# A change to a kernel

A Trainium2 kernel in raw Bass. Each change is traced through the code before it is run; then its result is given, and at the end why.

## The inputs

From the reference program:

~~~python
kernel_name = 'mk_perceiver_d2_seqx_r8_9b854c'
~~~

The reference program's inputs, by name, type and shape:

~~~text
x: float32 [128, 32, 128]
ctx_1024: float32 [128, 257, 128]
mask_1x1xSxS2_fk0: float32 [1, 1, 32, 257]
mask_BxS2_bk0: bool [128, 257]
L0_attn_w_qkv: float32 [128, 3072]
L0_attn_w_out: float32 [1024, 128]
L0_attn_b_out: float32 [128]
L0_ffn_ln1_weight: float32 [128]
L0_ffn_ln1_bias: float32 [128]
L0_ffn_ln2_weight: float32 [128]
L0_ffn_ln2_bias: float32 [128]
L0_ffn_qkv_weight: float32 [192, 128]
L0_ffn_proj_weight: float32 [128, 128]
L0_ffn_router_weight: float32 [128, 8]
L0_ffn_moe_w1: float32 [8, 128, 256]
L0_ffn_moe_w2: float32 [8, 256, 128]
L1_xattn_Wq: float32 [128, 128]
L1_xattn_Wk: float32 [128, 128]
L1_xattn_Wv: float32 [128, 128]
L1_xattn_Wo: float32 [128, 128]
L1_attn_norm_w: float32 [128]
L1_attn_Wq: float32 [128, 1024]
L1_attn_Wkv: float32 [128, 1024]
L1_attn_Wout: float32 [512, 128]
L1_attn_q_gamma: float32 [16, 64]
L1_attn_k_gamma: float32 [8, 64]
L1_ffn_w1s: float32 [128, 512]
L1_ffn_w2s: float32 [128, 512]
L1_ffn_w3s: float32 [512, 128]
L1_ffn_W1: float32 [8, 128, 512]
L1_ffn_W2: float32 [8, 128, 512]
L1_ffn_W3: float32 [8, 512, 128]
L1_ffn_Wg: float32 [128, 8]
~~~

## The kernel

This version passes the check below. Parts that the changes do not touch are left out, as marked.

~~~python
from contextlib import ExitStack
import numpy as np
import concourse.bass as bass
from concourse import mybir
ALU = mybir.AluOpType
ACT = mybir.ActivationFunctionType
F32 = mybir.dt.float32
U8 = mybir.dt.uint8
U32 = mybir.dt.uint32
AX = mybir.AxisListType.X
P = 128
B, S, D = 128, 32, 128
NT = B * S // P
BT = P // S
# ... lines 15 to 19 left out
ST = NT + 8
# ... lines 21 to 23 left out
def steps(eng, n, body, ways=2):
# ... lines 25 to 31 left out
def wait(eng, sem, value):
    if isinstance(value, int) and value <= 0:
        return
    eng.wait_ge(sem, value)
def wait_apart(eng, sem, value):
    wait(eng, sem, value)
    if not isinstance(value, int):
        eng.wait_ge(sem, 1)
def ts(t, w):
    return bass.ds(t * w, w)
# ... lines 42 to 44 left out
        def _(sp):
            for s in sems:
                sp.sem_clear(s)
class Core:
    def __init__(self, nc, ctx):
        self.semaphore = lambda name: ctx.enter_context(nc.semaphore(name))
def warm_up(pe, k, bank, n):
    for _ in range(n):
# ... lines 53 to 63 left out
        block = ctx.enter_context(nc.Block())
# ... lines 65 to 96 left out
        block = ctx.enter_context(nc.Block())
        @block.sync
        def _(sp):
            sp.dma_start(k.X[:, :, :], x.rearrange("(t b) s h -> (b s) t h", b=BT)).then_inc(xl, 16)
            for dst, src in consts:
                sp.dma_start(dst, src).then_inc(cl, 16)
            sp.wait_ge(cl, 16 * len(consts))
# ... lines 104 to 113 left out
        def sb(name, shape, dt=F32):
            return ctx.enter_context(nc.sbuf_tensor("glu_" + name, shape, dt))
        sems = []
        def sem(name):
            sems.append(ctx.enter_context(nc.semaphore("glu_" + name)))
            return sems[-1]
        WAYS = 4
# ... lines 121 to 123 left out
        xT = [sb(f"xT{i}", [P, P]) for i in range(2)]
        ge = [sb(f"gelu{i}", [P, JZ]) for i in range(2)]
        gh = [sb(f"gh{i}", [P, JZ]) for i in range(2)]
        gT = [sb(f"gh_T{i}", [JC, NJ * P]) for i in range(2)]
        pX, pG, pY, pH = k.bank[0], k.bank[5], k.bank[6], k.bank[7]
        pC = k.bank[1:5]
        landed = [sem(f"ctx_landed{i}") for i in range(WAYS)]
        normed = sem("x_normed")
        turned = sem("x_transposed")
        xt_ready = sem("xT_copied")
# ... lines 134 to 138 left out
        g_turned = sem("gh_transposed")
        gt_ready = sem("gh_T_copied")
        y_ready = sem("y_ready")
        added = sem("residual_chain")
        next_loaded = sem("next_weights_loaded")
        ctx.callback(clear_semaphores, nc, sems)
        block = ctx.enter_context(nc.Block())
        @block.sync
        def _(sp):
            def load(t, slot):
                sp.dma_start(cN[slot][:, :, :, :], ctxN[t]).then_inc(landed[slot], 16)
# ... lines 150 to 172 left out
            def transpose(t, slot):
                pe.wait_ge(normed, t + 1)
                wait(pe, xt_ready, t)
                pe.transpose(pX[:, 0:P], xn[slot % 2][:, :], k.ident[:, :]).then_inc(turned, 1)
# ... lines 177 to 239 left out
            def g_copy(t, slot):
                act.wait_ge(g_turned, t + 1)
                wait(act, y_ready, t - 1)
                act.activation(gT[slot % 2][:, :], pG[0:JC, 0:NJ * P], ACT.Copy).then_inc(gt_ready, 1)
# ... lines 244 to 270 left out
            def gate(t, slot):
                dve.wait_ge(ge_ready, t + 1)
                wait(dve, g_turned, t - 1)
                dve.tensor_tensor(gh[slot % 2][:, :], ge[slot % 2][:, :], pH[:, 0:JZ], ALU.mult).then_inc(gh_ready, 1)
            def add(t, slot):
                dve.wait_ge(y_ready, t + 1)
                residual_tile(dve, k, t, pY[:, 0:D], added, 2 * t)
# ... lines 278 to 296 left out
def spread(ap, n):
    return ap.unsqueeze(2).broadcast_to([ap.shape[0], ap.shape[1], n])
# ... lines 299 to 305 left out
        def sb(name, shape, dt=F32):
            return ctx.enter_context(nc.sbuf_tensor("lin_" + name, shape, dt))
        sems = []
        def sem(name):
            sems.append(ctx.enter_context(nc.semaphore("lin_" + name)))
            return sems[-1]
        xn = [sb(f"xn{i}", [P, D]) for i in range(2)]
        xT = [sb(f"xT{i}", [P, P]) for i in range(2)]
# ... lines 314 to 327 left out
        pB = k.bank[4:8]
        OC, MC = slice(0, P), slice(P, 2 * P)
        pA, pX, pY = pB[0:2], pB[2], pB[3]
        next_loaded = sem("next_weights_loaded")
        normed = sem("x_normed")
        turned = sem("x_transposed")
        xt_ready = sem("xT_copied")
# ... lines 335 to 342 left out
        a_made, a_copied = sem("A_made"), sem("A_copied")
        o_made, o_copied = sem("o_made"), sem("o_copied")
        y_made, pe_waited = sem("y_made"), sem("pe_waited")
        added = sem("residual_chain")
        ctx.callback(clear_semaphores, nc, sems)
        block = ctx.enter_context(nc.Block())
        @block.sync
        def _(sp):
            for dst, src in ahead:
                sp.dma_start(dst, src).then_inc(next_loaded, 16)
            sp.wait_ge(next_loaded, 16 * len(ahead))
# ... lines 354 to 445 left out
            def x_copy(t, slot):
                act.wait_ge(turned, t + 1)
                wait(act, v_made, 2 * (t - 2) + 2)
                act.activation(xT[slot][:, :], pX[:, MC], ACT.Copy).then_inc(xt_ready, 1)
# ... lines 450 to 521 left out
            def add(t):
                dve.wait_ge(y_made, t + 1)
                dve.wait_ge(biased, t + 1)
                residual_tile(dve, k, t, pY[:, MC], added, 2 * t)
# ... lines 526 to 568 left out
def stage_clamped_attention(nc, k, w_q, w_kv, wo, gam, nw, mask, slots, ahead):
# ... lines 570 to 575 left out
    with ExitStack() as ctx:
        def sb(name, shape, dt=F32):
            return ctx.enter_context(nc.sbuf_tensor("gqa_" + name, shape, dt))
        sems = []
        def sem(name):
            sems.append(ctx.enter_context(nc.semaphore("gqa_" + name)))
            return sems[-1]
# ... lines 583 to 586 left out
        xT = [sb(f"xT{i}", [P, P]) for i in range(2)]
# ... lines 588 to 609 left out
        normed, turned, xt_ready = sem("x_normed"), sem("x_transposed"), sem("xT_copied")
# ... lines 611 to 616 left out
        ot_made, ot_copied, y_made = sem("o_transposed"), sem("oT_copied"), sem("y_made")
        added = sem("residual_chain")
# ... lines 619 to 622 left out
        block = ctx.enter_context(nc.Block())
# ... lines 624 to 742 left out
        def _(act):
            def x_copy(t, slot):
                act.wait_ge(turned, t + 1)
                wait(act, kv_made, 2 * (t - 2) + 2)
                act.activation(xT[slot][:, :], pKV[1][:, 0:P], ACT.Copy, scale=nw[:, 0:1]).then_inc(xt_ready, 1)
# ... lines 748 to 865 left out
            def add(t):
                dve.wait_ge(y_made, t + 1)
                residual_tile(dve, k, t, pQ[0][:, 0:D], added, 2 * t)
# ... lines 869 to 910 left out
def stage_norm_transpose(nc, k, name, src, rows, wb=None, wr=None, hidden=False):
    with ExitStack() as ctx:
        def sb(nm, shape, dt=F32):
            return ctx.enter_context(nc.sbuf_tensor(f"{name}_{nm}", shape, dt))
        def sem(nm):
            return k.semaphore(f"{name}_{nm}")
        pT, pL = k.bank[0:3], k.bank[3]
        normed, turned, copied, kept = sem("normed"), sem("transposed"), sem("copied"), sem("hidden_kept")
        rstd = k.MS if hidden else k.RSTD
        l_made, l_copied = sem("logits_made"), sem("logits_copied")
        block = ctx.enter_context(nc.Block())
# ... lines 922 to 955 left out
def stage_batch_attention(nc, k, w_q, w_k, w_v, hdiag, cadd):
# ... lines 957 to 959 left out
    with ExitStack() as ctx:
        def sb(name, shape, dt=F32):
            return ctx.enter_context(nc.sbuf_tensor("bat_" + name, shape, dt))
        sems = []
        def sem(name):
            sems.append(ctx.enter_context(nc.semaphore("bat_" + name)))
            return sems[-1]
# ... lines 967 to 976 left out
        pS, pT, pO, pF = k.bank[0:4], k.bank[4:6], k.bank[6], k.bank[7]
# ... lines 978 to 980 left out
        ones_set, scaled = sem("ones_set"), sem("head_diag_scaled")
# ... lines 982 to 988 left out
        block = ctx.enter_context(nc.Block())
# ... lines 990 to 1177 left out
def stage_projection(nc, k, w):
    with ExitStack() as ctx:
        def sb(name, shape, dt=F32):
            return ctx.enter_context(nc.sbuf_tensor("prj_" + name, shape, dt))
        def sem(name):
            return k.semaphore("prj_" + name)
        at = [sb(f"o_T{i}", [P, P]) for i in range(2)]
        pY = k.bank[0:2]
        staged, made, chain, summed = (sem(n) for n in (
            "o_staged", "made", "chain", "x_summed"))
        block = ctx.enter_context(nc.Block())
        @block.scalar
        def _(act):
            def body(t, slot, first, last):
                wait_apart(act, made, t - 1)
                act.activation(at[slot][:, :], k.AT[:, t, :], ACT.Copy).then_inc(staged, 1)
            steps(act, NT, body)
        @block.tensor
        def _(pe):
            def body(t, slot, first, last):
                pe.wait_ge(staged, t + 1)
                wait(pe, chain, 2 * (t - 2) + 1)
                pe.matmul(pY[slot][:, 0:D], at[slot][:, :], w[:, :], start=True, stop=True).then_inc(made, 1)
            steps(pe, NT, body)
# ... lines 1202 to 1210 left out
        def _(pool):
            def body(t, slot, first, last):
                wait_apart(pool, chain, 2 * t + 1)
                pool.tensor_tensor(k.X[:, t, :], k.X[:, t, :], k.HID[:, t, :], ALU.add).then_inc(summed, 1)
            steps(pool, NT, body)
# ... lines 1216 to 1220 left out
def stage_route_two(nc, k, low, down):
    E = 8
    CAP = -(-(B * S * 2 * 5) // (E * 4))
    with ExitStack() as ctx:
        def sb(name, shape, dt=F32):
            return ctx.enter_context(nc.sbuf_tensor("top2_" + name, shape, dt))
        def sem(name):
            return k.semaphore("top2_" + name)
        ones = sb("ones", [P, P])
        top, top2, tot = sb("top", [P, NT]), sb("top2", [P, NT]), sb("total", [P, NT])
        pr, tmp, oh, sel = (sb(n, [P, NT, E]) for n in ("probs", "tmp", "onehot", "selected"))
        acc = [sb(f"prefix{i}", [P, NT, E]) for i in range(2)]
        pR, pC = k.bank[0], k.bank[1]
        ones_set, chain, exped, sel_ready, ranked = (sem(n) for n in (
            "ones_set", "chain", "exp_done", "selected_ready", "ranks_made"))
        shifted = sem("shifted")
        block = ctx.enter_context(nc.Block())
        @block.gpsimd
        def _(pool):
            pool.memset(ones[:, :], 1.0).then_inc(ones_set, 1)
        @block.scalar
        def _(act):
            act.wait_ge(shifted, 1)
            act.activation(pr[:, :, :], pr[:, :, :], ACT.Exp).then_inc(exped, 1)
        @block.tensor
        def _(pe):
            pe.wait_ge(ones_set, 1)
            pe.wait_ge(sel_ready, 1)
            pe.matmul(pR[:, 0:NT * E], low[:, :], sel[:, :, :], start=True, stop=True)
            pe.matmul(pC[:, 0:NT * E], ones[:, :], sel[:, :, :], start=True, stop=True).then_inc(ranked, 1)
        @block.vector
        def _(dve):
            count = [0]
            def link(ins):
                ins.then_inc(chain, 1)
                count[0] += 1
                dve.wait_ge(chain, count[0])
            link(dve.tensor_reduce(top[:, :], k.LG[:, :, :], AX, ALU.max))
            dve.tensor_tensor(pr[:, :, :], k.LG[:, :, :], spread(top[:, :], E), ALU.subtract).then_inc(shifted, 1)
# ... lines 1260 to 1271 left out
            dve.tensor_tensor(sel[:, :, :], sel[:, :, :], oh[:, :, :], ALU.add).then_inc(sel_ready, 1)
            dve.wait_ge(sel_ready, 1)
# ... lines 1274 to 1276 left out
            dve.wait_ge(ranked, 1)
# ... lines 1278 to 1289 left out
def stage_experts_two(nc, k, w1, w2):
    E, F = 8, 256
    NF = F // P
    TB = 4
    NB = NT // TB
    with ExitStack() as ctx:
        def sb(name, shape, dt=F32):
            return ctx.enter_context(nc.sbuf_tensor("moe_" + name, shape, dt))
        sems = []
        def sem(name):
            sems.append(ctx.enter_context(nc.semaphore("moe_" + name)))
            return sems[-1]
        ge = [sb(f"gelu{i}", [P, NF, TB * P]) for i in range(2)]
        pH = (k.bank[0:2], k.bank[2:4])
        pY = k.bank[4:6]
        h_made, gelued, y_made, added, stats = (sem(n) for n in ("h_made", "gelu_done", "y_made", "added", "stats"))
        ctx.callback(clear_semaphores, nc, sems)
        block = ctx.enter_context(nc.Block())
# ... lines 1308 to 1313 left out
        def _(pe):
            def h(b, e):
                n = E * b + e
                wait(pe, gelued, NF * (n - 1))
                for c in range(NF):
                    pe.matmul(pH[e % 2][c][:, :], w1[:, e, c * P:(c + 1) * P], k.LT[:, ts(b, TB), :],
                              start=True, stop=True).then_inc(h_made, 1)
            def y(n, e):
                pe.wait_ge(gelued, NF * n + NF)
                wait(pe, added, TB * (n - 1))
# ... lines 1324 to 1327 left out
                m.then_inc(y_made, 1)
# ... lines 1329 to 1337 left out
        def _(act):
            def body(b, first, last):
                for e in range(E):
                    n = E * b + e
                    wait(act, y_made, n - 1)
                    for c in range(NF):
                        act.wait_ge(h_made, NF * n + c + 1)
                        act.activation(ge[e % 2][:, c, :], pH[e % 2][c][:, :], ACT.Gelu_apprx_tanh)\
                            .then_inc(gelued, 1)
            blocks(act, body)
        @block.vector
        def _(dve):
            def body(b, first, last):
                for e in range(E):
                    n = E * b + e
                    dve.wait_ge(y_made, n + 1)
                    for i in range(TB):
                        t = b * TB + i
                        if e:
                            dve.wait_ge(added, TB * n - TB + i + 1)
                        dve.scalar_tensor_tensor(out=k.X[:, t, :], in0=pY[e % 2][:, i * D:(i + 1) * D],
                                                 scalar=k.COMB[:, t, e:e + 1], in1=k.X[:, t, :],
                                                 op0=ALU.mult, op1=ALU.add).then_inc(added, 1)
                wait_apart(dve, added, TB * (E * b + E))
# ... lines 1362 to 1394 stand in the diff
            def link(ins):
# ... lines 1396 to 1404 stand in the diff
            link(dve.tensor_copy(acc[0][:, :, :], in_tile))
            d, a = 1, 0
            while d < NT:
# ... lines 1408 to 1413 stand in the diff
            link(dve.tensor_reduce(ends[0][:, :], full[:, :, :], AX, ALU.add))
            link(dve.tensor_copy(need[:, :], ends[0][:, :]))
            d, n = 1, 0
            while d < E:
# ... lines 1418 to 1427 stand in the diff
            link(dve.tensor_tensor(tmp[:, :, :], tmp[:, :, :], ahead, ALU.add))
            link(dve.tensor_tensor(tmp[:, :, :], tmp[:, :, :], need[:, :].unsqueeze(1).broadcast_to([P, NT, E]),
# ... lines 1430 to 1668 stand in the diff
    with ExitStack() as ctx:
        def sb(name, shape, dt=F32):
            return ctx.enter_context(nc.sbuf_tensor("xat_" + name, shape, dt))
        sems = []
        def sem(name):
            sems.append(ctx.enter_context(nc.semaphore("xat_" + name)))
            return sems[-1]
        wq, wqr, wk, wv, wo, qtab, cosk, sink, hdiag, mask = preloaded
        woh = sb("w_out_of_head", [P, QH, P])
# ... lines 1678 to 1681 left out
        xT = [sb(f"xT{i}", [P, P]) for i in range(2)]
# ... lines 1683 to 1702 left out
        landed = [sem("ctx_landed0"), sem("ctx_landed1")]
        pad_landed = [sem("pad_landed0"), sem("pad_landed1")]
        normed, turned, xt_ready = sem("x_normed"), sem("x_transposed"), sem("xT_copied")
        q_made, q_mult, q_sum, q_spread = (sem(n) for n in ("q_made", "q_multiplied", "q_rotated", "q_spread"))
        kept, ck_ready, mkept, padded, mb_ready, negated = (sem(n) for n in (
# ... lines 1708 to 1713 left out
        y_made, added = sem("y_made"), sem("residual_chain")
        dve_waited, pool_waited = sem("dve_waited"), sem("pool_waited")
        ctx.callback(clear_semaphores, nc, sems)
        block = ctx.enter_context(nc.Block())
# ... lines 1718 to 1722 left out
        def half(t, slot):
            return t // 2 if isinstance(t, int) else (t - slot) // 2
        @block.sync
        def _(sp):
            def load(t, slot, first, last):
                wait(sp, kept, t - 1)
                wait(sp, padded, t - 1)
                sp.dma_start(pad[slot][:, :, :], d["xat_pad"][t].partition_broadcast(P)).then_inc(pad_landed[slot], 16)
                wait(sp, v_made, BT * (t - 1))
                wait(sp, ck_ready, t - 1)
                sp.dma_start(cT[slot][:, :, :], d["ctxT"][t]).then_inc(landed[slot], 16)
            steps(sp, NT, load)
            for dst, src in ahead:
                sp.dma_start(dst, src).then_inc(next_loaded, 16)
            sp.wait_ge(next_loaded, 16 * len(ahead))
# ... lines 1738 to 1873 left out
        def _(act):
            def x_copy(t, slot, at):
                act.wait_ge(turned, t + 1)
                wait(act, q_made, t - 1)
                act.activation(xT[slot][:, :], unit_bank(*at)[:, 0:P], ACT.Copy).then_inc(xt_ready, 1)
# ... lines 1879 to 2021 left out
            def add(t, at):
                dve.wait_ge(y_made, t + 1)
                residual_tile(dve, k, t, unit_bank(*at)[:, 0:P], added, 2 * t)
# ... lines 2025 to 2073 left out
def build(nc, a, out):
    with ExitStack() as ctx:
        k = Core(nc, ctx)
        def sb(name, shape, dt=F32):
            return ctx.enter_context(nc.sbuf_tensor(name, shape, dt))
        k.psum = ctx.enter_context(nc.psum_tensor("bank", [P, 8, 512], F32))
        k.bank = [k.psum[:, i, :] for i in range(8)]
        k.X = sb("X", [P, NT, D])
# ... lines 2082 to 2088 left out
        k.ident = sb("ident", [P, P])
# ... lines 2090 to 2093 left out
        low, down = sb("earlier_rows", [P, P]), sb("countdown", [P, 8])
        load_phase(nc, k, a["x"], [(k.ident[:, :], a["ident"])])
        with ExitStack() as early:
            def eb(name, shape):
                return early.enter_context(nc.sbuf_tensor(name, shape, F32))
# ... lines 2099 to 2123 left out
            with ExitStack() as moe:
                k.HID = moe.enter_context(nc.sbuf_tensor("hidden", [P, NT, D], F32))
                k.LT = moe.enter_context(nc.sbuf_tensor("ln_T", [P, NT, P], F32))
                k.AT = moe.enter_context(nc.sbuf_tensor("attn_T", [P, NT, P], F32))
                deviation_phase(nc, k, "ln3", twice=True)
                stage_norm_transpose(nc, k, "ln3b", k.X, k.AT, ln_b, hidden=True)
                stage_batch_attention(nc, k, *bat)
                stage_projection(nc, k, wproj)
                deviation_phase(nc, k, "ln3c")
                stage_norm_transpose(nc, k, "ln3d", k.HID, k.AT, ln_d, router)
                stage_route_two(nc, k, low, down)
                stage_experts_two(nc, k, *moe_w)
            deviation_phase(nc, k, "ln4")
            stage_cross_attention(nc, k, a, xat, for_clamped)
# ... lines 2138 to 2158 stand in the diff
    o["ident"] = np.eye(P, dtype=np.float32)
    ctx = np.zeros((B, JP, D), np.float32)
    ctx[:, :J] = g["ctx_1024"]
    o["ctxT"] = ctx.reshape(NT, BT, JP, D).transpose(0, 3, 1, 2)
    ctx_rows = np.zeros((NT, JR, BT, NJ, D), np.float32)
    ctx_rows[:, :JC] = ctx.reshape(NT, BT, NJ, JC, D).transpose(0, 3, 1, 2, 4)
    o["ctxN"] = ctx_rows
    row = np.arange(P)
    o["lin_wqkv"] = g["L0_attn_w_qkv"].reshape(D, 3, 2, 512)
# ... lines 2168 to 2182 left out
    o["bat_wproj"] = g["L0_ffn_proj_weight"].T
    o["bat_head_diag"] = ((row[:, None] % 32) // 8 == np.arange(4)[None]).astype(np.float32)
    o["bat_causal"] = np.where(row[:, None] >= row[None], 0.0, -1e30).astype(np.float32)
    o["moe_ln1"] = np.stack([g["L0_ffn_ln1_weight"], g["L0_ffn_ln1_bias"]], 1)
    o["moe_ln2"] = np.stack([g["L0_ffn_ln2_weight"], g["L0_ffn_ln2_bias"]], 1)
    o["moe_router"] = g["L0_ffn_router_weight"]
    o["earlier"] = (row[:, None] < row[None]).astype(np.float32)
    o["countdown"] = np.tile(np.arange(8, 0, -1, dtype=np.float32), (P, 1))
    o["moe_w1"] = g["L0_ffn_moe_w1"].transpose(1, 0, 2)
# ... lines 2192 to 2199 stand in the diff
    swap = np.arange(P) ^ 1
    m = g["L1_xattn_Wq"].T
    o["xat_wq"], o["xat_wq_rot"] = m, m[:, swap]
    o["xat_wk"], o["xat_wv"], o["xat_wo"] = g["L1_xattn_Wk"].T, g["L1_xattn_Wv"].T, g["L1_xattn_Wo"].T
    inv = (1.0 / 10000.0 ** (np.arange(0, 8, 2, dtype=np.float32) / 8)).astype(np.float32)
    angle = np.arange(J, dtype=np.float32)[:, None] * np.concatenate([inv, inv])[None]
    sign = np.where(np.arange(8) % 2, 1.0, -1.0)
    cos, sin = np.tile(np.cos(angle).T, (16, 1)), np.tile((np.sin(angle) * sign).T, (16, 1))
    o["xat_cos_k"], o["xat_sin_k"] = cos.astype(np.float32), sin[swap].astype(np.float32)
# ... lines 2209 to 2230 left out
~~~

## The check

Each version is built for the chip and then run in the instruction-level simulator with its race detector on. The run must end, and the outputs must be finite and agree with the reference within bounds. A version can fail by a data race, a semaphore race, a deadlock, NaN or inf, wrong values, a read of memory that it has not written, or a refusal by the build. The simulator fills memory that was never written with NaN and refuses most reads of bytes that still belong to an earlier tile.

## Change 1, to the kernel above

~~~diff
--- before.py
+++ after.py
@@ -1362,33 +1362,191 @@
                 for i in range(TB):
                     dve.bn_stats(k.BNS[:, b * TB + i, :], k.X[:, b * TB + i, :]).then_inc(stats, 1)
             blocks(dve, body)
-def stage_route_one(nc, k, low, down, at):
-    E = 8
+def stage_routed_experts(nc, k, low, down, at, shared, w12, w3, rows, results, out):
+    E, F = 8, 512
+    NF = F // P
+    TB = 4
+    NB, FIRST = NT // TB, 6
+    WAYS = 4
+    GROUPS = ((0, 8), (8, 16), (16, 24), (24, 28), (28, 32))
+    v1, v2, v3 = shared
     with ExitStack() as ctx:
         def sb(name, shape, dt=F32):
-            return ctx.enter_context(nc.sbuf_tensor("top1_" + name, shape, dt))
+            return ctx.enter_context(nc.sbuf_tensor(name, shape, dt))
+        sems = []
         def sem(name):
-            return k.semaphore("top1_" + name)
-        ones = sb("ones", [P, P])
-        sel, tmp = sb("selected", [P, NT, E]), sb("tmp", [P, NT, E])
-        acc = [sb(f"prefix{i}", [P, NT, E]) for i in range(2)]
-        top = sb("top", [P, NT])
-        need, full = sb("tokens_of", [P, E]), sb("tiles_compared", [P, E, NT])
-        ends = [sb(f"ends{i}", [P, E]) for i in range(2)]
-        past, te = sb("tiles_past", [P, ST, E]), sb("tile_expert", [P, ST])
-        pR, pC = k.bank[0], k.bank[1]
-        chain, ones_set, sel_ready, ranked = (sem(n) for n in (
-            "chain", "ones_set", "selected_ready", "ranks_made"))
+            sems.append(ctx.enter_context(nc.semaphore("last_" + name)))
+            return sems[-1]
+        ones = sb("top_ones", [P, P])
+        sel, tmp = sb("top_selected", [P, NT, E]), sb("top_tmp", [P, NT, E])
+        acc = [sb(f"top_prefix{i}", [P, NT, E]) for i in range(2)]
+        top = sb("top_top", [P, NT])
+        need, full = sb("top_tokens_of", [P, E]), sb("top_tiles_compared", [P, E, NT])
+        ends = [sb(f"top_ends{i}", [P, E]) for i in range(2)]
+        past, te = sb("top_tiles_past", [P, ST, E]), sb("top_tile_expert", [P, ST])
+        sa = [sb(f"glx_gelu{i}", [P, TB * P]) for i in range(2)]
+        sg = [sb(f"glx_gh{i}", [P, TB * P]) for i in range(2)]
+        xr = [sb(f"slt_rows{i}", [P, D]) for i in range(WAYS)]
+        xT = [sb(f"slt_xT{i}", [P, P]) for i in range(2)]
+        ta = [sb(f"slt_gelu{i}", [P, F]) for i in range(2)]
+        tg = [sb(f"slt_gh_T{i}", [P, F]) for i in range(2)]
+        we = [sb(f"slt_w{i}", [P, 2, F]) for i in range(2)]
+        yo = [sb(f"slt_y{i}", [P, D]) for i in range(2)]
+        pA, pB, pSY, pT = k.bank[0:2], k.bank[2:4], k.bank[4:6], k.bank[4:6]
+        pR, pC, pY = k.bank[6], k.bank[7], k.bank[6:8]
+        chain, ones_set, sel_ready, ranked, slots_known = (sem(n) for n in (
+            "chain", "ones_set", "selected_ready", "ranks_made", "slots_known"))
+        a_made, b_made, gelued, gated, sy_made, added = (sem(n) for n in (
+            "a_made", "b_made", "gelu_done", "gated", "shared_y_made", "shared_added"))
+        scattered, summed, kept = sem("rows_scattered"), sem("results_added"), sem("out_stored")
+        gathered = [sem(f"gathered{g}") for g in range(len(GROUPS))]
+        landed = [sem(f"rows_landed{i}") for i in range(WAYS)]
+        stored = [sem(f"y_stored{i}") for i in range(2)]
+        turned, xt_ready, picked, h_made, t_gelued, t_gated, y_made, y_copied = (sem(n) for n in (
+            "x_transposed", "xT_copied", "weights_picked", "h_made", "tile_gelu_done", "tile_gated", "y_made", "y_copied"))
+        ctx.callback(clear_semaphores, nc, sems)
         block = ctx.enter_context(nc.Block())
+        @block.sync
+        def _(sp):
+            def load(t, slot):
+                sp.dma_start(xr[slot][:, :], rows[ts(t, P), :]).then_inc(landed[slot], 16)
+            sp.wait_ge(scattered, 16 * NT)
+            for t in range(WAYS):
+                load(t, t)
+            with sp.Fori(0, ST // WAYS - 1) as i:
+                for w in range(WAYS):
+                    sp.wait_ge(turned, WAYS * i + w + 1)
+                    load(WAYS * i + w + WAYS, w)
+            rows_of = out.rearrange("(t b) s h -> (b s) t h", b=BT)
+            for g, (lo, hi) in enumerate(GROUPS):
+                sp.wait_ge(summed, g + 1)
+                sp.dma_start(rows_of[:, lo:hi, :], k.X[:, lo:hi, :]).then_inc(kept, 16)
+            sp.wait_ge(kept, 16 * len(GROUPS))
         @block.gpsimd
         def _(pool):
             pool.memset(ones[:, :], 1.0).then_inc(ones_set, 1)
+            pool.wait_ge(slots_known, 1)
+            for t in range(NT):
+                pool.indirect_dma_start(rows, bass.IndirectOffsetOnAxis(k.SLOT[:, t:t + 1], 0), k.XN[:, t, :],
+                                        None).then_inc(scattered, 16)
+            pool.wait_ge(scattered, 16 * NT)
+            with pool.Fori(0, ST // 2) as i:
+                for w in range(2):
+                    wait_apart(pool, y_copied, 2 * i + w + 1)
+                    pool.dma_start(results[ts(2 * i + w, P), :], yo[w][:, :]).then_inc(stored[w], 16)
+            pool.wait_ge(stored[0], 8 * ST)
+            pool.wait_ge(stored[1], 8 * ST)
+            for g, (lo, hi) in enumerate(GROUPS):
+                for t in range(lo, hi):
+                    pool.indirect_dma_start(k.XN[:, t, :], None, results,
+                                            bass.IndirectOffsetOnAxis(k.SLOT[:, t:t + 1], 0)).then_inc(gathered[g], 16)
         @block.tensor
         def _(pe):
-            pe.wait_ge(ones_set, 1)
-            pe.wait_ge(sel_ready, 1)
-            pe.matmul(pR[:, 0:NT * E], low[:, :], sel[:, :, :], start=True, stop=True)
-            pe.matmul(pC[:, 0:NT * E], ones[:, :], sel[:, :, :], start=True, stop=True).then_inc(ranked, 1)
+            def ab(b, c):
+                n = b * NF + c
+                x = k.LT[:, ts(b, TB), :]
+                wait(pe, gated, n - 1)
+                pe.matmul(pA[c % 2][:, :], v1[:, c * P:(c + 1) * P], x, start=True, stop=True).then_inc(a_made, 1)
+                pe.matmul(pB[c % 2][:, :], v2[:, c * P:(c + 1) * P], x, start=True, stop=True).then_inc(b_made, 1)
+            def shared_y(b, c):
+                pe.wait_ge(gated, b * NF + c + 1)
+                if c == 0:
+                    wait(pe, added, TB * (b - 1))
+                for i in range(TB):
+                    m = pe.matmul(pSY[b % 2][:, i * D:(i + 1) * D], sg[c % 2][:, i * P:(i + 1) * P], v3[:, c, :],
+                                  start=(c == 0 and i == 0), stop=(c == NF - 1 and i == TB - 1),
+                                  skip_group_check=True)
+                m.then_inc(sy_made, 1)
+            def ranks():
+                pe.wait_ge(ones_set, 1)
+                pe.wait_ge(sel_ready, 1)
+                pe.matmul(pR[:, 0:NT * E], low[:, :], sel[:, :, :], start=True, stop=True)
+                pe.matmul(pC[:, 0:NT * E], ones[:, :], sel[:, :, :], start=True, stop=True).then_inc(ranked, 1)
+            def transpose(t, slot):
+                pe.wait_ge(landed[slot], 16 * (t // WAYS + 1) if isinstance(t, int) else
+                           16 * ((t - slot) // WAYS + 1))
+                wait(pe, xt_ready, t - 1)
+                pe.transpose(pT[slot % 2][:, 0:P], xr[slot][:, :], k.ident[:, :]).then_inc(turned, 1)
+            def h(t, slot):
+                pe.wait_ge(xt_ready, t + 1)
+                pe.wait_ge(picked, t + 1)
+                wait(pe, t_gated, t - 1)
+                for half, bank in enumerate((pA, pB)):
+                    for c in range(NF):
+                        m = pe.matmul(bank[slot % 2][:, c * P:(c + 1) * P], we[slot % 2][:, half, c * P:(c + 1) * P],
+                                      xT[slot % 2][:, :], start=True, stop=True)
+                    m.then_inc(h_made, 1)
+            def y(t, slot):
+                e = pe.value_load(k.TE[0:1, ts(t, 1)], min_val=0, max_val=E - 1)
+                pe.wait_ge(t_gated, t + 1)
+                wait(pe, y_copied, t - 1)
+                for c in range(NF):
+                    m = pe.matmul(pY[slot % 2][:, 0:D], tg[slot % 2][:, c * P:(c + 1) * P],
+                                  w3[:, bass.ds(e * F + c * D, D)], start=(c == 0), stop=(c == NF - 1))
+                m.then_inc(y_made, 1)
+            def body(t, slot, first, last):
+                if first:
+                    transpose(t, slot)
+                if not last:
+                    transpose(t + 1, (slot + 1) % WAYS)
+                h(t, slot)
+                if not first:
+                    y(t - 1, (slot - 1) % WAYS)
+                if last:
+                    y(t, slot)
+            for b in range(FIRST):
+                for c in range(NF):
+                    ab(b, c)
+                    if c:
+                        shared_y(b, c - 1)
+                    elif b:
+                        shared_y(b - 1, NF - 1)
+                    if b == 0 and c == 0:
+                        ranks()
+            shared_y(FIRST - 1, NF - 1)
+            pe.wait_ge(added, TB * FIRST)
+            pe.wait_ge(slots_known, 1)
+            steps(pe, ST, body, WAYS)
+            for b in range(FIRST, NB):
+                for c in range(NF):
+                    ab(b, c)
+                    if c:
+                        shared_y(b, c - 1)
+                    elif b > FIRST:
+                        shared_y(b - 1, NF - 1)
+            shared_y(NB - 1, NF - 1)
+        @block.scalar
+        def _(act):
+            def shared_gelu(n, slot):
+                act.wait_ge(a_made, n + 1)
+                wait(act, gated, n - 1)
+                act.activation(sa[slot][:, :], pA[slot][:, :], ACT.Gelu).then_inc(gelued, 1)
+            def x_copy(t, slot):
+                act.wait_ge(turned, t + 1)
+                wait(act, h_made, 2 * (t - 1))
+                act.activation(xT[slot % 2][:, :], pT[slot % 2][:, 0:P], ACT.Copy).then_inc(xt_ready, 1)
+            def y_copy(t, slot):
+                act.wait_ge(y_made, t + 1)
+                half = t // 2 if isinstance(t, int) else (t - slot % 2) // 2
+                wait(act, stored[slot % 2], 16 * half)
+                act.activation(yo[slot % 2][:, :], pY[slot % 2][:, 0:D], ACT.Copy).then_inc(y_copied, 1)
+            def body(t, slot, first, last):
+                if first:
+                    x_copy(t, slot)
+                if not last:
+                    x_copy(t + 1, (slot + 1) % WAYS)
+                act.wait_ge(h_made, 2 * t + 1)
+                wait(act, t_gated, t - 1)
+                act.activation(ta[slot % 2][:, :], pA[slot % 2][:, :], ACT.Gelu).then_inc(t_gelued, 1)
+                if not first:
+                    y_copy(t - 1, (slot - 1) % WAYS)
+                if last:
+                    y_copy(t, slot)
+            for n in range(NF * FIRST):
+                shared_gelu(n, n % 2)
+            steps(act, ST, body, WAYS)
+            for n in range(NF * FIRST, NF * NB):
+                shared_gelu(n, n % 2)
         @block.vector
         def _(dve):
             count = [0]
@@ -1396,9 +1554,39 @@
                 ins.then_inc(chain, 1)
                 count[0] += 1
                 dve.wait_ge(chain, count[0])
+            def gate(b, c):
+                n = b * NF + c
+                dve.wait_ge(gelued, n + 1)
+                dve.wait_ge(b_made, n + 1)
+                wait(dve, sy_made, n - 1)
+                dve.tensor_tensor(sg[c % 2][:, :], sa[c % 2][:, :], pB[c % 2][:, :], ALU.mult).then_inc(gated, 1)
+            def add(b):
+                dve.wait_ge(sy_made, NF * b + NF)
+                dve.tensor_tensor(k.X[:, ts(b, TB), :], k.X[:, ts(b, TB), :],
+                                  pSY[b % 2][:, :].rearrange("p (i d) -> p i d", d=D), ALU.add).then_inc(added, TB)
+            def sum_results(g, lo, hi):
+                dve.wait_ge(gathered[g], 16 * (hi - lo))
+                dve.wait_ge(added, hi)
+                dve.tensor_tensor(k.X[:, lo:hi, :], k.X[:, lo:hi, :], k.XN[:, lo:hi, :], ALU.add).then_inc(summed, 1)
+            def pick(t, slot):
+                e = dve.value_load(k.TE[0:1, ts(t, 1)], min_val=0, max_val=E - 1)
+                wait(dve, h_made, 2 * (t - 1))
+                dve.tensor_copy(we[slot % 2][:, :, :], w12[:, ts(e, 2), :]).then_inc(picked, 1)
+            def body(t, slot, first, last):
+                if first:
+                    dve.wait_ge(slots_known, 1)
+                    pick(t, slot)
+                if not last:
+                    pick(t + 1, (slot + 1) % WAYS)
+                dve.wait_ge(t_gelued, t + 1)
+                dve.wait_ge(h_made, 2 * t + 2)
+                wait(dve, y_made, t - 1)
+                dve.tensor_tensor(tg[slot % 2][:, :], ta[slot % 2][:, :], pB[slot % 2][:, :],
+                                  ALU.mult).then_inc(t_gated, 1)
             link(dve.tensor_reduce(top[:, :], k.LG[:, :, :], AX, ALU.max))
             first_of(dve, link, tmp[:, :, :], sel[:, :, :], k.LG[:, :, :], top[:, :], down[:, :])
             dve.sem_inc(sel_ready, 1)
+            gate(0, 0)
             dve.wait_ge(ranked, 1)
             in_tile = pC[:, 0:NT * E].rearrange("p (t e) -> p t e", e=E)
             ahead = pR[:, 0:NT * E].rearrange("p (t e) -> p t e", e=E)
@@ -1408,6 +1596,7 @@
                 link(dve.tensor_copy(acc[1 - a][:, 0:d, :], acc[a][:, 0:d, :]))
                 link(dve.tensor_tensor(acc[1 - a][:, d:, :], acc[a][:, d:, :], acc[a][:, 0:NT - d, :], ALU.add))
                 d, a = 2 * d, 1 - a
+            gate(0, 1)
             link(dve.tensor_scalar(need[:, :], acc[a][:, NT - 1, :], 1.0 / P, None, ALU.mult))
             link(dve.tensor_tensor(full[:, :, :], spread(need[:, :], NT),
                                    at[:, 0:NT].unsqueeze(1).broadcast_to([P, E, NT]), ALU.is_gt))
@@ -1418,10 +1607,7 @@
                 link(dve.tensor_copy(ends[1 - n][:, 0:d], ends[n][:, 0:d]))
                 link(dve.tensor_tensor(ends[1 - n][:, d:], ends[n][:, d:], ends[n][:, 0:E - d], ALU.add))
                 d, n = 2 * d, 1 - n
-            link(dve.tensor_tensor(past[:, :, :], ends[n][:, :].unsqueeze(1).broadcast_to([P, ST, E]),
-                                   spread(at[:, :], E), ALU.is_le))
-            link(dve.tensor_reduce(te[:, :], past[:, :, :], AX, ALU.add))
-            link(dve.tensor_scalar(k.TE[:, :], te[:, :], float(E - 1), None, ALU.min))
+            gate(0, 2)
             link(dve.tensor_tensor(need[:, :], ends[n][:, :], need[:, :], ALU.subtract))
             link(dve.tensor_scalar(need[:, :], need[:, :], float(P), None, ALU.mult))
             link(dve.tensor_tensor(tmp[:, :, :], acc[a][:, :, :], in_tile, ALU.subtract))
@@ -1430,239 +1616,27 @@
                                    ALU.add))
             link(dve.tensor_tensor(tmp[:, :, :], tmp[:, :, :], sel[:, :, :], ALU.mult))
             link(dve.tensor_reduce(top[:, :], tmp[:, :, :], AX, ALU.add))
-            link(dve.tensor_copy(k.SLOT[:, :], top[:, :]))
-def stage_shared_expert(nc, k, part, shared, rows, out=None):
-    F = 512
-    NF = F // P
-    TB = 4
-    NB = NT // TB // 2
-    GROUP = NT // 4
-    w1, w2, w3 = shared
-    with ExitStack() as ctx:
-        def sb(name, shape, dt=F32):
-            return ctx.enter_context(nc.sbuf_tensor(f"glx{part}_" + name, shape, dt))
-        sems = []
-        def sem(name):
-            sems.append(ctx.enter_context(nc.semaphore(f"glx{part}_" + name)))
-            return sems[-1]
-        ga = [sb(f"gelu{i}", [P, TB * P]) for i in range(2)]
-        gh = [sb(f"gh{i}", [P, TB * P]) for i in range(2)]
-        pA, pB, pY = k.bank[0:2], k.bank[2:4], k.bank[4:6]
-        a_made, b_made, gelued, gated, y_made, added = (sem(n) for n in (
-            "a_made", "b_made", "gelu_done", "gated", "y_made", "added"))
-        scattered, summed, stored = sem("rows_scattered"), sem("results_added"), sem("out_stored")
-        gathered = [sem(f"gathered{g}") for g in range(4)]
-        ctx.callback(clear_semaphores, nc, sems)
-        block = ctx.enter_context(nc.Block())
-        @block.sync
-        def _(sp):
-            if part:
-                rows_of = out.rearrange("(t b) s h -> (b s) t h", b=BT)
-                for g in range(4):
-                    r = slice(GROUP * g, GROUP * g + GROUP)
-                    sp.wait_ge(summed, g + 1)
-                    sp.dma_start(rows_of[:, r, :], k.X[:, r, :]).then_inc(stored, 16)
-                sp.wait_ge(stored, 64)
-        @block.gpsimd
-        def _(pool):
-            if part == 0:
-                for t in range(NT):
-                    pool.indirect_dma_start(rows, bass.IndirectOffsetOnAxis(k.SLOT[:, t:t + 1], 0), k.XN[:, t, :],
-                                            None).then_inc(scattered, 16)
-                pool.wait_ge(scattered, 16 * NT)
-            else:
-                for t in range(NT):
-                    pool.indirect_dma_start(k.XN[:, t, :], None, rows,
-                                            bass.IndirectOffsetOnAxis(k.SLOT[:, t:t + 1], 0))\
-                        .then_inc(gathered[t // GROUP], 16)
-        @block.tensor
-        def _(pe):
-            def ab(b, c):
-                n = b * NF + c
-                x = k.LT[:, TB * (NB * part + b):TB * (NB * part + b) + TB, :]
-                wait(pe, gated, n - 1)
-                pe.matmul(pA[c % 2][:, :], w1[:, c * P:(c + 1) * P], x, start=True, stop=True).then_inc(a_made, 1)
-                pe.matmul(pB[c % 2][:, :], w2[:, c * P:(c + 1) * P], x, start=True, stop=True).then_inc(b_made, 1)
-            def y(b, c):
-                pe.wait_ge(gated, b * NF + c + 1)
-                if c == 0:
-                    wait(pe, added, TB * (b - 1))
-                for i in range(TB):
-                    m = pe.matmul(pY[b % 2][:, i * D:(i + 1) * D], gh[c % 2][:, i * P:(i + 1) * P], w3[:, c, :],
-                                  start=(c == 0 and i == 0), stop=(c == NF - 1 and i == TB - 1),
-                                  skip_group_check=True)
-                m.then_inc(y_made, 1)
-            for b in range(NB):
-                for c in range(NF):
-                    ab(b, c)
-                    if c:
-                        y(b, c - 1)
-                    elif b:
-                        y(b - 1, NF - 1)
-            y(NB - 1, NF - 1)
-        @block.scalar
-        def _(act):
-            for n in range(NB * NF):
-                act.wait_ge(a_made, n + 1)
-                wait(act, gated, n - 1)
-                act.activation(ga[n % 2][:, :], pA[n % 2][:, :], ACT.Gelu).then_inc(gelued, 1)
-        @block.vector
-        def _(dve):
-            def gate(b, c):
-                n = b * NF + c
-                dve.wait_ge(gelued, n + 1)
-                dve.wait_ge(b_made, n + 1)
-                wait(dve, y_made, n - 1)
-                dve.tensor_tensor(gh[c % 2][:, :], ga[c % 2][:, :], pB[c % 2][:, :], ALU.mult).then_inc(gated, 1)
-            def add(b):
-                t = TB * (NB * part + b)
-                dve.wait_ge(y_made, NF * b + NF)
-                dve.tensor_tensor(k.X[:, t:t + TB, :], k.X[:, t:t + TB, :],
-                                  pY[b % 2][:, :].rearrange("p (i d) -> p i d", d=D), ALU.add).then_inc(added, TB)
-            def results(g):
-                r = slice(GROUP * g, GROUP * g + GROUP)
-                dve.wait_ge(gathered[g], 16 * GROUP)
-                dve.wait_ge(added, TB * min(NB, max(0, 2 * g - 2)))
-                dve.tensor_tensor(k.X[:, r, :], k.X[:, r, :], k.XN[:, r, :], ALU.add).then_inc(summed, 1)
-            for b in range(NB):
+            link(dve.tensor_tensor(past[:, :, :], ends[n][:, :].unsqueeze(1).broadcast_to([P, ST, E]),
+                                   spread(at[:, :], E), ALU.is_le))
+            link(dve.tensor_reduce(te[:, :], past[:, :, :], AX, ALU.add))
+            link(dve.tensor_scalar(k.TE[:, :], te[:, :], float(E - 1), None, ALU.min))
+            dve.tensor_copy(k.SLOT[:, :], top[:, :]).then_inc(slots_known, 1)
+            gate(0, 3)
+            for b in range(1, FIRST):
                 for c in range(NF):
                     gate(b, c)
-                    if c == 1 and b:
+                    if c == 1:
                         add(b - 1)
-                    if c == 2 and b and part:
-                        results(b - 1)
+            add(FIRST - 1)
+            steps(dve, ST, body, WAYS)
+            for b in range(FIRST, NB):
+                for c in range(NF):
+                    gate(b, c)
+                    if c == 1 and b > FIRST:
+                        add(b - 1)
             add(NB - 1)
-            if part:
-                results(3)
-def stage_slot_tiles(nc, k, w1, w2, w3, xs, ys):
-    F = 512
-    NF = F // P
-    WAYS = 4
-    with ExitStack() as ctx:
-        def sb(name, shape, dt=F32):
-            return ctx.enter_context(nc.sbuf_tensor("slt_" + name, shape, dt))
-        sems = []
-        def sem(name):
-            sems.append(ctx.enter_context(nc.semaphore("slt_" + name)))
-            return sems[-1]
-        xr = [sb(f"rows{i}", [P, D]) for i in range(WAYS)]
-        xT = [sb(f"xT{i}", [P, P]) for i in range(2)]
-        ga, gh, gT = ([sb(f"{n}{i}", [P, F]) for i in range(2)] for n in ("gelu", "gh", "gh_T"))
-        yo = [sb(f"y{i}", [P, D]) for i in range(2)]
-        pT, pA, pB, pG, pY = k.bank[0:2], k.bank[2:4], k.bank[4:6], k.bank[6], k.bank[7]
-        landed = [sem(f"rows_landed{i}") for i in range(WAYS)]
-        stored = [sem(f"y_stored{i}") for i in range(2)]
-        turned, xt_ready, h_made, gelued, gated, g_turned, g_ready, y_made, y_copied = (sem(n) for n in (
-            "x_transposed", "xT_copied", "h_made", "gelu_done", "gated", "gh_transposed", "gh_T_copied",
-            "y_made", "y_copied"))
-        ctx.callback(clear_semaphores, nc, sems)
-        block = ctx.enter_context(nc.Block())
-        @block.sync
-        def _(sp):
-            def load(t, slot):
-                sp.dma_start(xr[slot][:, :], xs[ts(t, P), :]).then_inc(landed[slot], 16)
-            for t in range(WAYS):
-                load(t, t)
-            with sp.Fori(0, ST // WAYS - 1) as i:
-                for w in range(WAYS):
-                    sp.wait_ge(turned, WAYS * i + w + 1)
-                    load(WAYS * i + w + WAYS, w)
-        @block.gpsimd
-        def _(pool):
-            with pool.Fori(0, ST // 2) as i:
-                for w in range(2):
-                    wait_apart(pool, y_copied, 2 * i + w + 1)
-                    pool.dma_start(ys[ts(2 * i + w, P), :], yo[w][:, :]).then_inc(stored[w], 16)
-            pool.wait_ge(stored[0], 8 * ST)
-            pool.wait_ge(stored[1], 8 * ST)
-        @block.tensor
-        def _(pe):
-            def expert(t):
-                return pe.value_load(k.TE[0:1, ts(t, 1)], min_val=0, max_val=7)
-            def transpose(t, slot):
-                pe.wait_ge(landed[slot], 16 * (t // WAYS + 1) if isinstance(t, int) else
-                           16 * ((t - slot) // WAYS + 1))
-                wait(pe, xt_ready, t - 1)
-                pe.transpose(pT[slot % 2][:, 0:P], xr[slot][:, :], k.ident[:, :]).then_inc(turned, 1)
-            def h(t, slot):
-                e = expert(t)
-                pe.wait_ge(xt_ready, t + 1)
-                wait(pe, gated, t - 1)
-                pe.matmul(pA[slot % 2][:, :], xT[slot % 2][:, :], w1[:, ts(e, F)], start=True,
-                          stop=True).then_inc(h_made, 1)
-                pe.matmul(pB[slot % 2][:, :], xT[slot % 2][:, :], w2[:, ts(e, F)], start=True,
-                          stop=True).then_inc(h_made, 1)
-            def g_transpose(t, slot):
-                pe.wait_ge(gated, t + 1)
-                wait(pe, g_ready, t)
-                for c in range(NF):
-                    m = pe.transpose(pG[:, c * P:(c + 1) * P], gh[slot % 2][:, c * P:(c + 1) * P], k.ident[:, :])
-                m.then_inc(g_turned, 1)
-            def y(t, slot):
-                e = expert(t)
-                pe.wait_ge(g_ready, t + 1)
-                wait(pe, y_copied, t)
-                for c in range(NF):
-                    m = pe.matmul(pY[:, 0:D], gT[slot % 2][:, c * P:(c + 1) * P], w3[:, bass.ds(e * F + c * D, D)],
-                                  start=(c == 0), stop=(c == NF - 1))
-                m.then_inc(y_made, 1)
-            def body(t, slot, first, last):
-                if first:
-                    transpose(t, slot)
-                if not last:
-                    transpose(t + 1, (slot + 1) % WAYS)
-                h(t, slot)
-                if not isinstance(t, int) or t >= 2:
-                    y(t - 2, (slot - 2) % WAYS)
-                if not first:
-                    g_transpose(t - 1, (slot - 1) % WAYS)
-                if last:
-                    y(t - 1, (slot - 1) % WAYS)
-                    g_transpose(t, slot)
-                    y(t, slot)
-            steps(pe, ST, body, WAYS)
-        @block.scalar
-        def _(act):
-            def x_copy(t, slot):
-                act.wait_ge(turned, t + 1)
-                wait(act, h_made, 2 * (t - 1))
-                act.activation(xT[slot % 2][:, :], pT[slot % 2][:, 0:P], ACT.Copy).then_inc(xt_ready, 1)
-            def y_copy(t, slot):
-                act.wait_ge(y_made, t + 1)
-                half = t // 2 if isinstance(t, int) else (t - slot % 2) // 2
-                wait(act, stored[slot % 2], 16 * half)
-                act.activation(yo[slot % 2][:, :], pY[:, 0:D], ACT.Copy).then_inc(y_copied, 1)
-            def body(t, slot, first, last):
-                if first:
-                    x_copy(t, slot)
-                if not last:
-                    x_copy(t + 1, (slot + 1) % WAYS)
-                act.wait_ge(h_made, 2 * t + 1)
-                wait(act, gated, t - 1)
-                act.activation(ga[slot % 2][:, :], pA[slot % 2][:, :], ACT.Gelu).then_inc(gelued, 1)
-                if not isinstance(t, int) or t >= 2:
-                    y_copy(t - 2, (slot - 2) % WAYS)
-                if last:
-                    y_copy(t - 1, (slot - 1) % WAYS)
-                    y_copy(t, slot)
-            steps(act, ST, body, WAYS)
-        @block.vector
-        def _(dve):
-            def g_copy(t, slot):
-                dve.wait_ge(g_turned, t + 1)
-                wait(dve, y_made, t - 1)
-                dve.tensor_copy(gT[slot % 2][:, :], pG[:, :]).then_inc(g_ready, 1)
-            def body(t, slot, first, last):
-                dve.wait_ge(gelued, t + 1)
-                dve.wait_ge(h_made, 2 * t + 2)
-                wait(dve, g_turned, t - 1)
-                dve.tensor_tensor(gh[slot % 2][:, :], ga[slot % 2][:, :], pB[slot % 2][:, :],
-                                  ALU.mult).then_inc(gated, 1)
-                if not first:
-                    g_copy(t - 1, (slot - 1) % WAYS)
-                if last:
-                    g_copy(t, slot)
-            steps(dve, ST, body, WAYS)
+            for g, (lo, hi) in enumerate(GROUPS):
+                sum_results(g, lo, hi)
 def stage_cross_attention(nc, k, d, preloaded, ahead):
     G, QH, HD = 4, 4, 8
     PADDED = 1e9
@@ -2138,21 +2112,18 @@
         k.SLOT = sb("slot_of_token", [P, NT], U32)
         k.TE = sb("expert_of_tile", [P, ST], U32)
         counts, router = sb("counts", [P, ST]), sb("glx_router", [P, 8])
-        w1, w2, w3 = (sb(f"expert_w{i}", [P, 8 * 512]) for i in (1, 2, 3))
+        w12, w3 = sb("expert_w12", [P, 16, 512]), sb("expert_w3", [P, 8 * 512])
         shared = [sb("shared_w1", [P, 512]), sb("shared_w2", [P, 512]), sb("shared_w3", [P, 4, D])]
         for_last = [(counts[:, :], a["counts"]), (router[:, :], a["glx_router"]),
                     (shared[0][:, :], a["glx_shared1"][0]), (shared[1][:, :], a["glx_shared2"][0]),
                     (shared[2][:, :, :], a["glx_shared3"][0]),
-                    (w1[:, :], a["glx_w1"]), (w2[:, :], a["glx_w2"]), (w3[:, :], a["glx_w3"])]
+                    (w12[:, :, :], a["glx_w12"]), (w3[:, :], a["glx_w3"])]
         deviation_phase(nc, k, "ln5", rms=True)
         stage_clamped_attention(nc, k, *gqa, a["slot_rows"], for_last)
         k.LT, k.XN = sb("ln6_T", [P, NT, P]), sb("rows_normed", [P, NT, D])
         deviation_phase(nc, k, "ln6")
         stage_norm_transpose(nc, k, "ln6a", k.X, k.XN, wr=router)
-        stage_route_one(nc, k, low, down, counts)
-        stage_shared_expert(nc, k, 0, shared, a["slot_rows"])
-        stage_slot_tiles(nc, k, w1, w2, w3, a["slot_rows"], a["slot_results"])
-        stage_shared_expert(nc, k, 1, shared, a["slot_results"], out)
+        stage_routed_experts(nc, k, low, down, counts, shared, w12, w3, a["slot_rows"], a["slot_results"], out)
 def layouts(i):
     g = {n: np.ascontiguousarray(v) for n, v in i.items()}
     o = {"x": g["x"]}
@@ -2192,8 +2163,7 @@
     o["moe_w2"] = g["L0_ffn_moe_w2"].reshape(8, 2, P, D).transpose(2, 0, 1, 3)
     o["counts"] = np.tile(np.arange(ST, dtype=np.float32), (P, 1))
     o["glx_router"] = g["L1_ffn_Wg"]
-    o["glx_w1"] = g["L1_ffn_W1"].transpose(1, 0, 2).reshape(P, -1)
-    o["glx_w2"] = g["L1_ffn_W2"].transpose(1, 0, 2).reshape(P, -1)
+    o["glx_w12"] = np.stack([g["L1_ffn_W1"], g["L1_ffn_W2"]], 1).transpose(2, 0, 1, 3).reshape(P, 16, 512)
     o["glx_w3"] = g["L1_ffn_W3"].reshape(8, 4, P, D).transpose(2, 0, 1, 3).reshape(P, -1)
     o["glx_shared1"], o["glx_shared2"] = g["L1_ffn_w1s"][None], g["L1_ffn_w2s"][None]
     o["glx_shared3"] = g["L1_ffn_w3s"].reshape(1, 4, P, D).transpose(0, 2, 1, 3)
~~~

### Trace

1. The diff, in order.
- The last four stages become one, `stage_routed_experts`. It has about forty SBUF tensors, sems `last_*`, and banks pA 0-1, pB 2-3, pSY and pT both 4-5, pR 6, pC 7, pY 6-7.
- sync: `load` after `scattered`, then `out` in five GROUPS. gpsimd: memset, scatters, result stores, gathers.
- tensor: shared blocks 0-5 with `ranks()` inside, 40 slot tiles, shared blocks 6-7. The hidden layer is now made transposed, from `we`.
- scalar: the same three phases.
- vector: `gate`, `add`, `sum_results`, `pick`; the routing chain is interleaved with gates; `past`/`te`/`TE` move later; SLOT's copy signals `slots_known`.
- build: `w12` [P,16,512] replaces w1 and w2. layouts: `glx_w12`.

2. Start-up order: can PE and DVE block each other? PE issues ab(0,0), then `ranks()`, waiting `sel_ready` 1. DVE makes sel, does `sem_inc(sel_ready, 1)` after linked work, then gate(0,0) needs gelued 1 and b_made 1. Both come from ab(0,0), which precedes ranks. gate(0,1) needs ab(0,1), whose wait value is 0. gate(0,2) needs gelued 3 and sy_made 1; ab(0,2) waits gated 1, and shared_y(0,0) waits gated 1. gate(0,3) needs sy_made 2, and shared_y(0,1) waits gated 2. No cycle.

3. Shared pipeline, n=b*4+c. `sg[c%2]` is rewritten by gate n after `sy_made` n-1, the count after shared_y n-2, its last reader. `sa` waits `gated` n-1, as do pA and pB in ab. For n=5, gated 4 means gate 3 is done, hence gelu 3 too. add(0) sits after gate(1,1) and waits sy_made 4; shared_y(0,3) follows ab(1,0), which waits gated 3. shared_y(2,0) reuses bank 4 after `added` 4, which is add(0). The start flag is only on c=0, i=0; the Trainium skill's PSUM page says that clears the bank's bits, so later column slices overwrite first and accumulate afterwards. Nothing else writes that bank while its group is open.

4. Routing values. Does moving `past` below the `need` updates alter it? It reads `ends[n]` and `at`; the moved-over lines write need, tmp and top only. `gate` has its own local n, so it does not disturb the outer one. TE is written through `link`, waited on by DVE, before the SLOT copy starts; `slots_known` 1 therefore covers TE for PE and SLOT for pool. `in_tile` and `ahead` (banks 7 and 6) are read in linked instructions before it, and PE first writes pY after `pe.wait_ge(slots_known, 1)`. Values and order hold.

5. Changeover at FIRST=6. PE waits `added` 24 before the first transpose into bank 4; add(5) is DVE's sixth increment of 4, and it waits sy_made 24, already issued as shared_y(5,3). pA and pB: shared_y(5,3) waited gated 24, so every shared read has ended. Does bank 4 or 5 remain read by ACT when shared_y(6,0) starts? h(39) waited `xt_ready` 40, the last x_copy. ab(6,0) rewrites bank 0 with only gated 23, but y(39) ahead of it on PE waited `t_gated` 40, and that gate waited `t_gelued` 40. Closed.

6. Routed tiles.
- t=0: transpose(0), transpose(1), h(0) waits xt_ready 1 and picked 1. DVE's pick(0) has no effective h_made wait. ACT does x_copy(0), x_copy(1), gelu(0) on h_made 1. DVE does pick(1), then its gate on t_gelued 1 and h_made 2.
- t=10: transpose(11) waits xt_ready 10, x_copy(9), the former reader of bank 5. h(10) waits xt_ready 11, picked 11, t_gated 9; tile 8 was the last user of pA[0] and pB[0]. y(9) waits t_gated 10 and y_copied 8; y_copy(7) last read bank 7. ACT's x_copy(11) waits h_made 20, so h(9) has released xT[1]. `ta[0]` waits t_gated 9. DVE's pick(11) waits h_made 20, releasing we[1] after h(9). tg[0] waits y_made 9, so y(8) is done.
- t=39: y(38), then y(39) waiting t_gated 40. ACT issues gelu(39) before y_copy(38), so y(39) is not stuck behind its own copy. y(39) waits y_copied 38, which is y_copy(37), in ACT's body(38).
Each wait listed here looks to earlier work on another queue, so no cycle appears.

7. Half signalling: `h_made` rises once after the four A matmuls and once after the four B ones. The skill's TensorE page says matmuls complete in program order, so 2t+1 covers A and 2t+2 covers B. Four start=True matmuls in one bank clear bits, not data, and none accumulates on another.

8. Layout of the new operands. glx_w12: stack gives [8,2,128,512]; transpose(2,0,1,3) gives [128,8,2,512], reshaped to rows 2e and 2e+1. `ts(e, 2)` with e at most 7 ends at 16, in bounds. `we[..][:, half, c*P:...]` is [D,128] as stationary, xT is [D, token], so pA chunk c is [f, token]. tg chunk c is then stationary for y, against w3 at e*512+c*128, which matches its [P,8,4,D] layout. The result is [token, D] without the former transposes.

9. DMA. SP loads rows after `scattered` 512, all 32 scatters. Four first loads plus 9*4=36 make 40. Each slot reload waits `turned`, so one load is in flight per landed sem. Stores: yo[0] at t=10 waits stored[0] 80, five earlier stores; the final waits are 320 each, 20 stores. y_copy(t-1) at slot 3 gives (t-1-1)//2, correct for odd tiles. Gathers overwrite k.XN after scattered 512 and read results after both 320s. Groups of 8,8,8,4,4 match 16*(hi-lo), each waited only at its full count. Padding rows rely on the slot_rows initialisation passed to `stage_clamped_attention`, whose body is omitted but unchanged here.

10. Output: sum_results waits `added` hi; after add(7) the count is 32. At b=7, c=1, add(6) waits sy_made 28, issued after ab(7,0). add(5) is not repeated, since `b > FIRST` is required. SP stores after summed g+1. k.X slices 0-32 are covered once.

11. Cleanup and legality. `clear_semaphores` is registered before the Block, so it runs after it, and every DMA sem has been waited out. The sem list is 33 long, well below 256 alone. Pool touches no PSUM; each DVE op reads at most one PSUM tensor. w12 plus w3 is 48 KiB as before. New stage buffers come to roughly 35 KiB beside about 105 KiB of visible persistent tensors, far from 208 KiB. Names `top_`, `glx_`, `slt_` differ from `top2_` and from `glx_router`. `dve.value_load` is new on that engine; its TE source is written and waited for, although register use inside `steps` cannot be counted because its body is left out.

12. Weighing: no fault was met. The riskiest new access is pT on pSY's banks, closed by `pe.wait_ge(added, TB * FIRST)` going in and by h(39)'s `xt_ready` wait coming out. Remaining doubt lies in the DVE register load inside the loop. The forecast is a pass.

Verdict before the run: it passes the check (chance of passing: 85 in 100).

### Result

The version passed the check. It also gave the right result on a Trainium2 chip.

## Why change 1 passed

A near version failed with a data race:

~~~text
RaceCondition: Single-core race (core 0)
READ(X) without proper synchronization with prior op WRITE(X) which is DVE instruction #4577, but this READ is only synchronized with DVE instructions through #4576.
Prior Instruction I-14627 : DVE TensorTensor out=[dt.float32@X_set+3584:[[4096, 128], [1, 512]]] in=[dt.float32@X_set+3584:[[4096, 128], [1, 512]], dt.float32@bank_set+2560:[[4096, 128], [1, 512]]] op=AluOpType.add  update:S[last_shared_added]+=4
[cut]
~~~

From that version to this one:

~~~diff
--- before.py
+++ after.py
@@ -1567,4 +1567,5 @@
             def sum_results(g, lo, hi):
                 dve.wait_ge(gathered[g], 16 * (hi - lo))
+                dve.wait_ge(added, hi)
                 dve.tensor_tensor(k.X[:, lo:hi, :], k.X[:, lo:hi, :], k.XN[:, lo:hi, :], ALU.add).then_inc(summed, 1)
             def pick(t, slot):
~~~

The easiest place to break is DVE reading tiles of `k.X` that DVE itself has just written. `add(NB - 1)` writes tiles 28 to 31. `sum_results(4, 28, 32)` later reads them on the same queue. In the passing version `dve.wait_ge(added, hi)` holds that read until `added` is 32, the value after `add(7)`; the only other wait in `sum_results`, on `gathered[4]`, concerns the gathers into `k.XN`.

The near version lacks only that line. Its message names the DVE add at X offset 3584, which is 28*128, length 512, bank offset 2560 (bank 5, `pSY[1]`), incrementing `last_shared_added`: that is `add(7)`. The reader is cut; it is likely `sum_results(4, 28, 32)`. The reader is covered through #4576, the instruction before the add, likely `gate(7,3)`: `gated` 32 releases the last `shared_y`, whose `sy_made` 32 `add(7)` waits for. Nothing then waits for `add(7)` itself.

The rule is from the message and the Trainium skill's VectorE page: queue order and DRAIN do not make a same-engine read-after-write safe. That page also reports one intervening DVE op removing the staleness it measured, and four sums intervene here, so harm from the near version on a chip is unclear and not run. The old `results(2)` and `results(3)` were protected by their own `added` wait.

The trace in hindsight. The forecast was right. Step 10 decided it, quoting that `sum_results` waits `added` hi with 32 after `add(7)`, but it never said that the wait guards DVE against its own earlier write. Step 12 ranked the banks shared by `pT` and `pSY` as riskiest instead. Step 1 is false in "about forty SBUF tensors": the new stage makes 30. The 33 semaphores, 35 KiB of stage buffers and the tile counts recount correctly. Steps 6, 9 and 11 leaned on omitted bodies: `steps`, and for padding rows `stage_clamped_attention`. The passing runs settle the doubt over `dve.value_load` in the loop for this kernel.

To carry over. When stages are merged and one Vector instruction reads SBUF that an earlier Vector instruction wrote, look for a wait or an explicit drain that covers that writer, such as a wait on its own semaphore at a count including its last increment, as `added` 32 does here for tiles 28 to 31.
